# A change to a kernel

A Trainium2 kernel in raw Bass for eight cores. Each change is traced through the code before it is run; then its result is given, and at the end why.

## The inputs

The reference program's inputs, by name, type and shape, before any split over the cores:

~~~text
L0_attn_x: float32 [4, 1024, 128]
L0_attn_ln_w: float32 [128]
L0_attn_ln_b: float32 [128]
L0_attn_W_in: float32 [128, 512]
L0_attn_conv_w: float32 [256, 1, 4]
L0_attn_conv_b: float32 [256]
L0_attn_W_xproj: float32 [256, 136]
L0_attn_W_dt: float32 [8, 256]
L0_attn_b_dt: float32 [256]
L0_attn_A_log: float32 [256, 64]
L0_attn_D: float32 [256]
L0_attn_W_out: float32 [256, 128]
L0_ffn_wqkv: float32 [2, 128, 1536]
L0_ffn_q_scale: float32 [2, 64]
L0_ffn_k_scale: float32 [2, 64]
L0_ffn_wo: float32 [2, 512, 128]
L0_ffn_ln_g: float32 [2, 128]
L0_ffn_ln_b: float32 [2, 128]
L0_ffn_w1: float32 [2, 128, 682]
L0_ffn_b1: float32 [2, 682]
L0_ffn_w2: float32 [2, 341, 128]
L0_ffn_b2: float32 [2, 128]
L0_c: float32 [4, 128]
L0_wmod: float32 [128, 768]
~~~

## The kernel

This version passes the check below. Parts that the changes do not touch are left out, as marked.

~~~python
from contextlib import ExitStack
import numpy as np
import concourse.bass as bass
from concourse import mybir
F32 = mybir.dt.float32
BF16 = mybir.dt.bfloat16
ALU = mybir.AluOpType
ACT = mybir.ActivationFunctionType
AX = mybir.AxisListType.X
P = 128
BATCHES = 4
CORES = 8
PARTS = CORES // BATCHES
L = 1024
BANK = 512
NC2 = L // BANK
D = 128
HALVES = 2
DI = HALVES * P
NS = 64
TAPS = 4
RANK = D // 16
GRP = 32
NG = 2 * NS // GRP
LAYERS = 2
HEADS = 8
DH = 64
WIN = 64
PAIRS = HEADS // 2
INNER = HEADS * DH
HID = int(D * 4 * 2 / 3)
FB = 3
FROWS = [min(P, HID - P * f) for f in range(FB)]
OWN = 9 * WIN
REACH = LAYERS * (WIN + 2)
HALO = 4
LIVE = OWN + HALO
WARM = L - LIVE
OFF = L - OWN
LW = LIVE // NC2
KEPT = L - OWN
assert OWN - REACH + HALO >= KEPT and LIVE % NC2 == 0
AW = OWN + WIN
CW = AW // NC2
A0 = L - AW
NWIN = OWN // WIN
CWIN = CW // WIN
ATILES = AW // P
BLOCKS = 2 * PAIRS
STEPS = NC2 * BLOCKS
CCOLS = [(WIN - HALO, CW), (CW, AW)]
FCOLS = [(WIN, CW), (CW, AW)]
TILES = BANK // P
T_BLOCKS = 4
T_PAIRS = T_BLOCKS // 2
TURNED = T_BLOCKS * P
UPRIGHT = LIVE - TURNED
T0 = L - TURNED
ROWS_B = 4
EARLY = 320
STATES = 3
TURNS = 4
DA_BANK = 4
HT_BANK = 3
UP_BANK = 2
POOL_SERIES = 1
EPS = 1e-5
GELU = "gelu_and_others"
EXP = "exp_and_others"
LOG = "natural_log"
SILU = "silu_and_others"
LOG_EXP = "natural_log_exp_and_others"
LN2 = float(np.log(2.0))
NORM_SHIFT = 20
LN_SLACK = 2e-7
class Steps:
    def __init__(self, eng, sem):
        self.eng, self.sem, self.k = eng, sem, 0
    def done(self, inst):
        inst.then_inc(self.sem, 1)
        self.k += 1
        return self.k
    def wait(self, k=None):
        self.eng.wait_ge(self.sem, self.k if k is None else k)
FFN_IN_ATTN = {7: [("wo", 0, 0)], 8: [("dev", 0, 0)], 9: [("var", 0, 0)], 11: [("norm", 0, 0)]}
FFN_BETWEEN = [[("ag", 0, 0), ("wo", 1, 0), ("ag", 0, 1), ("ag", 0, 2), ("dev", 1, 0), ("w2", 0, 0), ("var", 1, 0)],
               [("ag", 0, 0), ("wo", 1, 0), ("ag", 0, 1), ("dev", 1, 0), ("ag", 0, 2), ("var", 1, 0), ("w2", 0, 0)]]
FFN_IN_PROJ = {0: [("norm", 1, 0)], 1: [("ag", 1, 0)], 3: [("ag", 1, 1)], 4: [("ag", 1, 2)], 6: [("w2", 1, 0)]}
VALUES_AT = {8: (0, 1), 9: (2,), 10: (3,), 11: (4,)}
ACT_NORM_AT = {8: 0, 11: 1, 12: 2}
DVE_NORM_AT = {9: (0, 1), 10: (2, 3), 11: (4,), 12: (5,)}
QUERY_NORMS_AT = 12
INV_AT = (13, 14, 15, 16)
LATE_INV_AT = {1: range(0, 4)}
PREPARE_AT = range(11, 17)
WO_BANKS = (5, 4)
W2_BANKS = (3, 5)
def row_banks(ch, f, last):
    return (0, 1) if f == 1 and (ch == 0 or last) else (6, 7)
VECS = {"ln_w": 1, "ln_b": 1, "c": 1, "flag": 1, "conv_b": HALVES, "D": HALVES, "qk": 4 * LAYERS,
        "ln_g": LAYERS, "ln_b2": LAYERS, "b2": LAYERS, "b1": 2 * FB * LAYERS}
def adaln_block(nc, x, vecs, W_in, conv_w, W_xproj, W_dt, A_log, W_out, wqkv, wo, w1, w2, wmod,
                k_ident, k_centre, k_heads, k_spread, k_mask, k_tables, out):
    b_rows = nc.dram_tensor("b_rows", (NS, L), F32, kind="Internal").ap()
    c_rows = nc.dram_tensor("c_rows", (NS, UPRIGHT), F32, kind="Internal").ap()
    with ExitStack() as ctx:
        def sb(name, shape, dt=F32):
            return ctx.enter_context(nc.sbuf_tensor(name, shape, dt))
        def sem(name):
            return ctx.enter_context(nc.semaphore(name))
        ps = ctx.enter_context(nc.psum_tensor("ps", [P, 8, BANK], F32))
        def banks(first, n=NC2, rows=slice(0, P)):
            return ps[rows, first:first + n, :].rearrange("p a b -> p (a b)")
# ... lines 114 to 140 left out
        ARENA = 35700
        arena = sb("arena", [P, ARENA])
        used = [0]
        def carve(n):
            a = arena[:, used[0]:used[0] + n]
            used[0] += n
            assert used[0] <= ARENA, used[0]
            return a
        def carve3(a, n):
            return carve(a * n).rearrange("p (a n) -> p a n", a=a)
# ... lines 151 to 159 left out
        A = carve3(HALVES, NS)
# ... lines 161 to 163 left out
        diagD = carve3(HALVES, P)
        C_cols = carve3(T_BLOCKS, NS)
        C_up = carve3(NS, UPRIGHT)
        B_row = [carve(L) for _ in range(ROWS_B)]
# ... lines 168 to 171 left out
        du = carve3(HALVES, L)
        dBu = [carve3(HALVES, L) for _ in range(2)] + [u]
        hst_all = carve(STATES * HALVES * LIVE)
        hst = [hst_all[:, k * HALVES * LIVE:(k + 1) * HALVES * LIVE].rearrange("p (a n) -> p a n", a=HALVES)
               for k in range(STATES)]
        bc = carve(L)
        wmod_s = hst_all[:, 0:6 * D]
        convw = hst_all[:, 6 * D:6 * D + P * TAPS]
        dtr = lnB[0:RANK + 1, :]
        spY, spL = dBu[0], dBu[1]
        spT = hst_all[:, 6 * D + P * TAPS:6 * D + P * TAPS + HALVES * L].rearrange("p (a n) -> p a n", a=HALVES)
        LN_TILES = ((P, TILES), (P, TILES), (WIN, CWIN))
        N_SCALED = 6
        def decay(m):
            return banks(DA_BANK + NC2 * m)
        def pair_of(k):
            return slice(2 * k, 2 * k + 2)
        def layer_weights(take):
            return {"qkv": take(3 * INNER), "rot": take(2 * INNER), "o": take(PAIRS * D), "1": take(2 * HID),
                    "2": take(FB * D), "tables": take(4 * AW)}
# ... lines 192 to 194 left out
        def take_first(n):
            taken[0] += n
            return first_weights[:, taken[0] - n:taken[0]]
# ... lines 198 to 216 left out
        nrest = carve(CW)
        nparts = carve(CW // 2).bitcast(BF16)
        nmax = carve3(2, PAIRS)
        qinv = carve3(NWIN + 1, PAIRS)
        ssum = carve3(2, PAIRS)
        srec = carve3(2, PAIRS)
        fdev, fsq = lnB[:, 0:CW], lnB[:, BANK:BANK + CW]
        names = """consts_in mod_in mamba_in attn_in silu_c mod_ps mod_sb consts_ok prep_ok a_ok
            x_in ln_dev ln_sq ln_var_ps ln_eps ln_rstd ln_bc ln_kept hres_ok xn_ok xi_ps conv_ok xc_ps z_ps u_ok zs_ok
            dtr_ps dtr_ok bc_ps bc_ok b_out c_out c_in dt_ps sp_abs sp_y series_ok sp_ok du_ok
            ct_ps ct_ok dbu_ok dbp_ok tail_ok da_ok h_ok hc_ok y_acc ht_ps ht_ok yt_acc y_up silu_z gated gated_t back_ps gated_up
            mix_ps x1_ok batch_ok
            ident16_ok qbd_ok w0_in w1_in w0_ok w1_ok hs_ok v_ps v_ok v_moved qk_ps sq_ok ss_ps halves_ok raw_ok
            norm_log norm_exp norm_min norm_hi norm_rest norm_mid norm_ok inv_ps qcol_ps q_ok k_ok
            sim_ps max_ok exp_ok sum_ok rsum_ok prob_ok pt_ps pt_ok o_ps o_act o_dve wo_ps attn_ok fs_ok
            f_dev f_sq f_kept f_var f_eps f_rstd f_bc f_norm f_in ag_ps g_ok ff_ok w2_ps f_out
            end_ok stored
            vec_step act_step pool_step pool_series marks""".split()
        s = {n: sem(n) for n in names}
        b_in = [sem(f"b_in{k}") for k in range(ROWS_B)]
# ... lines 237 to 245 left out
        def layer_loads(l):
            full = (FB - 1) * P
            return [(w_qkv[l], wqkv[l]), (tables[l], k_tables),
                    (w_o[l], wo[l].rearrange("(a p) n -> p a n", p=P)), (w_1[l], w1[l]),
                    (w_2[l][:, 0:FB - 1, :], w2[l, 0:full].rearrange("(a p) n -> p a n", p=P)),
                    (w_2[l][0:FROWS[-1], FB - 1, :], w2[l, full:HID])]
        N_LOADS = len(layer_loads(0))
        weights_in, weights_ok = [s["w0_in"], s["w1_in"]], [s["w0_ok"], s["w1_ok"]]
        def head_halves(w):
            return w[:, 0:2 * INNER].rearrange("p (h a d) -> p h a d", a=2, d=DH // 2)
        def table(act, name):
            act.sem_inc(s["marks"], 1)
            act.preload_act_table_set(name)
        block = ctx.enter_context(nc.Block())
        @block.sync
        def _(sp):
            for dst, src in norm_loads:
                sp.dma_start(dst, src).then_inc(s["x_in"], 16)
            for dst, src in mod_loads:
                sp.dma_start(dst, src).then_inc(s["mod_in"], 16)
            for dst, src in mamba_loads:
                sp.dma_start(dst, src).then_inc(s["mamba_in"], 16)
            for dst, src in layer_loads(0):
                sp.dma_start(dst, src).then_inc(weights_in[0], 16)
            sp.dma_start(heads[:], k_heads).then_inc(s["consts_in"], 16)
            def b_load(G):
                sp.dma_start(B_row[G % ROWS_B], b_rows[G:G + 1].broadcast_to([P, L])).then_inc(b_in[G % ROWS_B], 16)
            sp.wait_ge(s["bc_ok"], NC2)
            sp.dma_start(b_rows, bc[0:NS]).then_inc(s["b_out"], 16)
            sp.dma_start(c_rows, bc[NS:2 * NS, WARM:T0]).then_inc(s["c_out"], 16)
            sp.wait_ge(s["b_out"], 16)
            for G in range(2):
                b_load(G)
            sp.wait_ge(s["c_out"], 16)
            sp.dma_start(C_up, c_rows.unsqueeze(0).broadcast_to([P, NS, UPRIGHT])).then_inc(s["c_in"], 16)
            for G in range(2, ROWS_B):
                b_load(G)
            for G in range(ROWS_B, NS):
                sp.wait_ge(s["dbu_ok"], HALVES + G - ROWS_B)
                if G > ROWS_B:
                    sp.wait_ge(s["dbp_ok"], HALVES * (G - ROWS_B))
                b_load(G)
            sp.wait_ge(s["batch_ok"], NC2)
            for dst, src in layer_loads(1):
                sp.dma_start(dst, src).then_inc(weights_in[1], 16)
            for l in range(LAYERS):
                sp.wait_ge(s["v_ok"], ATILES * (l + 1) + 2)
                sp.dma_start(vtok[0:WIN, 1:NWIN:2, :], vtok[WIN:P, 0:NWIN - 1:2, :]).then_inc(s["v_moved"], 16)
                sp.dma_start(vtok[WIN:P, 1:NWIN:2, :], vtok[0:WIN, 2:NWIN:2, :]).then_inc(s["v_moved"], 16)
            for ch, (c0, c1) in enumerate(FCOLS):
                sp.wait_ge(s["end_ok"], ch + 1)
                sp.dma_start(out[:, c0 - WIN:c1 - WIN], xT[:, A0 + c0:A0 + c1]).then_inc(s["stored"], 16)
            sp.wait_ge(s["stored"], 16 * NC2)
        @block.tensor
        def _(pe):
            def variances(bank, squares, t0, width, tiles):
                for t in range(tiles):
                    mm = pe.matmul(ps[0:width, bank, t:t + 1], squares[:, t0 + t * width:t0 + (t + 1) * width],
                                   mean_col[:], start=True, stop=True)
                return mm
            def on_all_rows(bank, ch, width, tiles):
                for t in range(tiles):
                    mm = pe.matmul(ps[:, bank, t * width:(t + 1) * width],
                                   rstd[0:width, ch, t:t + 1].broadcast_to([width, P]), ident[0:width, 0:width],
                                   start=True, stop=True)
                return mm
            def deviations(src, waits):
                for ch in range(NC2):
                    pe.wait_ge(*waits[ch])
                    x_ch = src(ch)
                    pe.matmul(ps[:, 4 + ch, 0:x_ch.shape[1]], centre[:], x_ch, start=True, stop=True)\
                        .then_inc(s["ln_dev"], 1)
            def ln_variances(q):
                for ch in range(NC2):
                    pe.wait_ge(s["ln_sq"], NC2 * q + ch + 1)
                    variances(6 + ch, lnB, ch * BANK, *LN_TILES[q]).then_inc(s["ln_var_ps"], 1)
            def ln_roots(q):
                for ch in range(NC2):
                    pe.wait_ge(s["ln_rstd"], NC2 * q + ch + 1)
                    on_all_rows(6 + ch, ch, *LN_TILES[q]).then_inc(s["ln_bc"], 1)
            def chunk(ap, ch, width=BANK, first=0):
                return ap[:, first + ch * width:first + (ch + 1) * width]
            for name in ("ss_ps", "pt_ps", "o_ps"):
# ... lines 329 to 350 left out
            for m in (1, 0):
                pe.wait_ge(s["u_ok"], HALVES - m)
                for ch in range(NC2):
                    mm = pe.matmul(ps[0:RANK, 2 + ch, :], w_x[:, m, 0:RANK], chunk(u[:, m, :], ch),
                                   start=(m == 1), stop=(m == 0), skip_group_check=True)
            mm.then_inc(s["dtr_ps"], 1)
            def bc_rows(ch):
                for m in range(HALVES):
                    mm = pe.matmul(ps[:, 4 + ch, :], w_x[:, m, RANK:], chunk(u[:, m, :], ch),
                                   start=(m == 0), stop=(m == HALVES - 1))
                mm.then_inc(s["bc_ps"], 1)
            def step_rows(m):
                for ch in range(NC2):
                    mm = pe.matmul(ps[:, 2 - 2 * m + ch, :], w_dt[0:RANK + 1, m * P:(m + 1) * P], chunk(dtr, ch),
                                   start=True, stop=True)
                mm.then_inc(s["dt_ps"], 1)
            pe.wait_ge(s["ln_kept"], NC2 * 2)
            bc_rows(0)
            pe.wait_ge(s["dtr_ok"], 1)
            step_rows(0)
            bc_rows(1)
# ... lines 372 to 378 left out
            mm.then_inc(s["z_ps"], 1)
            pe.wait_ge(s["bc_ok"], NC2)
            for m in range(HALVES):
                mm = pe.matmul(ps[:, 4, m * UPRIGHT:(m + 1) * UPRIGHT], w_in[:, DI + m * P:DI + (m + 1) * P],
                               xn[:, TAPS - 1 + WARM:TAPS - 1 + T0], start=(m == 0), stop=True, skip_group_check=True)
            mm.then_inc(s["z_ps"], 1)
            for b in range(T_BLOCKS):
                for m in range(HALVES):
                    mm = pe.matmul(ps[:, 5, b * NS:(b + 1) * NS], u[:, m, T0 + b * P:T0 + (b + 1) * P],
                                   w_x[:, m, RANK + NS:], start=(b == 0 and m == 0), stop=(m == HALVES - 1),
                                   skip_group_check=True)
            mm.then_inc(s["ct_ps"], 1)
            pe.wait_ge(s["du_ok"], HALVES)
            for b in range(T_BLOCKS):
                for m in range(HALVES):
                    pe.matmul(ps[:, b // 2, b % 2 * DI + m * P:b % 2 * DI + (m + 1) * P],
                              u[:, m, T0 + b * P:T0 + (b + 1) * P], diagD[:, m, :],
                              start=(b % 2 == 0 and m == 0), stop=False, skip_group_check=True)
            for m in range(HALVES):
                mm = pe.matmul(ps[:, UP_BANK, m * UPRIGHT:(m + 1) * UPRIGHT], diagD[:, m, :], u[:, m, WARM:T0],
                               start=(m == 0), stop=False, skip_group_check=True)
            mm.then_inc(s["y_acc"], 1)
            def turn_pair(G, k):
                bank = ps[:, HT_BANK if G < NS - 1 or k == 0 else 6, :]
                pe.wait_ge(s["h_ok"], HALVES * (G + 1))
                if G or k:
                    if G < NS - 1 or k == 0:
                        pe.wait_ge(s["ht_ok"], T_PAIRS * G + k)
                for b in range(2):
                    for m in range(HALVES):
                        tokens = slice(UPRIGHT + (2 * k + b) * P, UPRIGHT + (2 * k + b + 1) * P)
                        mm = pe.transpose(bank[:, b * DI + m * P:b * DI + (m + 1) * P], hst[G % STATES][:, m, tokens],
                                          ident[:])
                mm.then_inc(s["ht_ps"], 1)
            def sum_pair(G, k):
                pe.wait_ge(s["ht_ok"], T_PAIRS * G + k + 1)
                pe.matmul(ps[:, k, :], ident[:], turned_C[(T_PAIRS * G + k) % TURNS], start=False, stop=False,
                          skip_group_check=True).then_inc(s["yt_acc"], 1)
            def sum_upright(G):
                pe.wait_ge(s["hc_ok"], G + 1)
                pe.matmul(ps[:, UP_BANK, 0:HALVES * UPRIGHT], ident[:], up_C[G % 2].rearrange("p a n -> p (a n)"),
                          start=False, stop=False, skip_group_check=True).then_inc(s["y_up"], 1)
            for G in range(NS):
                turn_pair(G, 0)
                if G:
                    sum_pair(G - 1, 1)
                    sum_upright(G - 1)
                turn_pair(G, 1)
                sum_pair(G, 0)
            sum_pair(NS - 1, 1)
# ... lines 429 to 449 left out
            def project(l, st):
                ch, j = st // BLOCKS, st % BLOCKS
                c0, c1 = CCOLS[ch]
                col = (j % 2) * INNER + (j // 2) * P
                if j == 0:
                    pe.wait_ge(s["hs_ok"], NC2 * l + ch + 1)
                pe.wait_ge(s["halves_ok"], STEPS * l + st + 1)
                pe.matmul(ps[:, st % 2, 0:c1 - c0], w_qkv[l][:, col:col + P], hs[:, c0:c1], start=True, stop=True)
                pe.matmul(ps[:, 2 + st % 2, 0:c1 - c0], w_rot[l][:, col:col + P], hs[:, c0:c1],
                          start=True, stop=True).then_inc(s["qk_ps"], 1)
            def values(l, t):
                n = ATILES * l + t
                pe.wait_ge(s["v_ok"], n + 1)
                pe.matmul(ps[:, 6 + n % 2, :], hs[:, t * P:(t + 1) * P], w_qkv[l][:, 2 * INNER:],
                          start=True, stop=True).then_inc(s["v_ps"], 1)
            def norms(l, st):
                ch, j = st // BLOCKS, st % BLOCKS
                pe.wait_ge(s["sq_ok"], STEPS * l + st + 3)
                width = CCOLS[ch][1] - CCOLS[ch][0]
                pe.matmul(ps[0:3 * GRP, 4 + ch, 0:width], heads[:, j, :], qsq[:, st % 2, 0:width],
                          start=(j == 0), stop=(j == BLOCKS - 1)).then_inc(s["ss_ps"], 1)
            def query_norms(l, ch):
                pe.wait_ge(s["norm_min"], NC2 * l + ch + 1)
                c0 = CCOLS[ch][0]
                for w in range(max(ch * CWIN, 1), (ch + 1) * CWIN):
                    cols = slice(w * WIN - c0, (w + 1) * WIN - c0)
                    for h in range(2):
                        mm = pe.matmul(ps[h * DH:(h + 1) * DH, 4 + ch, w % CWIN * PAIRS:(w % CWIN + 1) * PAIRS],
                                       ninv[0:2 * BLOCKS, cols], ident[0:2 * BLOCKS, h:2 * BLOCKS:4],
                                       start=True, stop=True)
                mm.then_inc(s["qcol_ps"], 1)
            def inverse(l, f):
                ch, hp = f // PAIRS, f % PAIRS
                pe.wait_ge(s["norm_ok"], NC2 * l + ch + 1)
                if f > 1:
                    pe.wait_ge(s["k_ok"], NC2 * PAIRS * l + f)
                else:
                    pe.wait_ge(s["v_ok"], ATILES * (l + 1) + 2)
                width = CCOLS[ch][1] - CCOLS[ch][0]
                pe.matmul(ps[:, 6 + f % 2, 0:width], unhead[0:3 * GRP, 2 * hp + 1, :], nparts[0:3 * GRP, 0:width],
                          start=True, stop=True).then_inc(s["inv_ps"], 1)
            def scores(l, w):
                n = NWIN * l + w
                pe.wait_ge(s["exp_ok"], n + 1)
                if (w + 1) % CWIN in (0, 1):
                    pe.wait_ge(s["k_ok"], PAIRS * (NC2 * l + (w + 1) // CWIN + 1) + 1)
                pe.matmul(ps[:, n % 2, :], ident16[:], mask[:, min(w, 1), :], start=True, stop=False,
                          skip_group_check=True)
                for hp in range(PAIRS):
                    mm = pe.matmul(ps[:, n % 2, hp * P:(hp + 1) * P], qbd[:, hp, w + 1, :],
                                   kT[:, hp, w * WIN:(w + 2) * WIN], start=False, stop=True, skip_group_check=True)
                mm.then_inc(s["sim_ps"], 1)
            def turn(l, w):
                n = NWIN * l + w
                pe.wait_ge(s["prob_ok"], n + 3)
                pe.wait_ge(s["pt_ok"], n + 1)
                for hp in range(PAIRS):
                    mm = pe.transpose(ps[:, 2 + n % 2, hp * P:(hp + 1) * P], pr[:, n % 2, hp * P:(hp + 1) * P], ident[:])
                mm.then_inc(s["pt_ps"], 1)
            def weigh(l, w):
                n = NWIN * l + w
                pe.wait_ge(s["pt_ok"], n + 3)
                if w % 2:
                    pe.wait_ge(s["v_moved"], 32 * (l + 1))
                for half in ("o_act", "o_dve"):
                    pe.wait_ge(s[half], n + 1)
                for hp in range(PAIRS):
                    mm = pe.matmul(ps[:, 4, hp * P:(hp + 1) * P], vtok[:, w, hp * P:(hp + 1) * P],
                                   pT[:, n % 2, hp * P:(hp + 1) * P], start=True, stop=True)
                mm.then_inc(s["o_ps"], 1)
            def ffn(l, what, ch, f):
                K = NC2 * l + ch
# ... lines 522 to 532 left out
                if what == "dev":
                    pe.wait_ge(s["fs_ok"], K + 1)
                    if ch:
                        pe.wait_ge(s["f_in"], K)
                    pe.matmul(ps[:, 5, 0:width], centre[:], fs[:, c0:c1], start=True, stop=True).then_inc(s["f_dev"], 1)
                if what == "var":
                    pe.wait_ge(s["f_sq"], K + 1)
# ... lines 540 to 544 left out
                if what == "ag":
# ... lines 546 to 555 left out
                    pe.matmul(ps[0:rows, g_bank, 0:width], w_1[l][:, HID + o:HID + o + rows], fin[:, c0:c1],
                              start=True, stop=True).then_inc(s["ag_ps"], 1)
                if what == "w2":
                    for k, rows in enumerate(FROWS):
# ... lines 560 to 603 left out
        def _(act):
            own = Steps(act, s["act_step"])
            def ln_squares(q):
                width, tiles = LN_TILES[q]
                for ch in range(NC2):
                    act.wait_ge(s["ln_dev"], NC2 * q + ch + 1)
                    act.activation(lnB[:, ch * BANK:ch * BANK + width * tiles], ps[:, 4 + ch, 0:width * tiles],
                                   ACT.Square).then_inc(s["ln_sq"], 1)
            def ln_eps(q):
                width, tiles = LN_TILES[q]
                for ch in range(NC2):
                    act.wait_ge(s["ln_var_ps"], NC2 * q + ch + 1)
                    act.activation(ln_var[0:width, ch, 0:tiles], ps[0:width, 6 + ch, 0:tiles], ACT.Identity,
                                   bias=epsv[0:width, 0:1]).then_inc(s["ln_eps"], 1)
# ... lines 618 to 628 left out
            own.done(act.activation(A, A, ACT.Exp))
            own.wait()
            act.mul(A, A, -1.0).then_inc(s["a_ok"], 1)
            def rows_copy(ch):
                act.wait_ge(s["bc_ps"], ch + 1)
                act.copy(bc[:, ch * BANK:(ch + 1) * BANK], ps[:, 4 + ch, :]).then_inc(s["bc_ok"], 1)
            for m in range(HALVES):
                rows_copy(m)
                act.wait_ge(s["dt_ps"], m + 1)
                act.activation(spY[:, m, :], banks(2 - 2 * m), ACT.Abs).then_inc(s["sp_abs"], 1)
                act.wait_ge(s["sp_abs"], m + 1)
                act.activation(spY[:, m, :], spY[:, m, :], ACT.Exp, scale=-1.0).then_inc(s["sp_y"], 1)
            act.wait_ge(s["sp_y"], HALVES)
            table(act, LOG)
            for m in range(HALVES):
                act.activation(spL[:, m, :], spY[:, m, :], ACT.Ln, bias=epsv[:, 1:2]).then_inc(s["sp_ok"], 1)
            act.wait_ge(s["z_ps"], 1)
            act.copy(zt.rearrange("p a n -> p (a n)"), banks(6)).then_inc(s["zs_ok"], 1)
# ... lines 647 to 651 left out
            def decays(G, m):
                if G:
                    act.wait_ge(s["h_ok"], HALVES * (G - 1) + m + 1)
                act.activation(decay(m), steps[:, m, :], ACT.Exp, scale=A[:, m, G:G + 1]).then_inc(s["da_ok"], 1)
            def turned_outputs(G, k):
                n = T_PAIRS * G + k
                bank = ps[:, HT_BANK if G < NS - 1 or k == 0 else 6, :]
                act.wait_ge(s["ht_ps"], n + 1)
                if n >= TURNS:
                    act.wait_ge(s["yt_acc"], n - TURNS + 1)
                for b in range(2):
                    o = act.activation(turned_C[n % TURNS][:, b * DI:(b + 1) * DI], bank[:, b * DI:(b + 1) * DI], ACT.Copy,
                                       scale=C_cols[:, 2 * k + b, G:G + 1])
                o.then_inc(s["ht_ok"], 1)
# ... lines 666 to 688 left out
            def squares(l, st):
                n = STEPS * l + st
                act.wait_ge(s["qk_ps"], n + 1)
                act.wait_ge(s["ss_ps"], n + 1)
                width = CCOLS[st // BLOCKS][1] - CCOLS[st // BLOCKS][0]
                act.activation(qsq[:, st % 2, 0:width], ps[:, st % 2, 0:width], ACT.Square).then_inc(s["sq_ok"], 1)
            def value_copy(l, t):
                n = ATILES * l + t
                act.wait_ge(s["v_ps"], n + 1)
                act.copy(vtok[:, 2 * t, :], ps[:, 6 + n % 2, :]).then_inc(s["v_ok"], 1)
# ... lines 699 to 719 left out
            def exps(l, w):
                n = NWIN * l + w
                act.wait_ge(s["max_ok"], n + 1)
                act.wait_ge(s["prob_ok"], n + 1)
                for hp in range(PAIRS):
                    cols = slice(hp * P, (hp + 1) * P)
                    e = act.activation(ex[:, n % 2, cols], ps[:, n % 2, cols], ACT.Exp, bias=nmax[:, n % 2, hp:hp + 1],
                                       scale=qinv[:, w + 1, hp:hp + 1])
                e.then_inc(s["exp_ok"], 1)
            def turned(l, w):
                n = NWIN * l + w
                act.wait_ge(s["pt_ps"], n + 3)
                act.wait_ge(s["o_ps"], n + 1)
                act.copy(pT[:, n % 2, :], ps[:, 2 + n % 2, :]).then_inc(s["pt_ok"], 1)
            def head_out(l, w):
                act.wait_ge(s["o_ps"], NWIN * l + w + 3)
                act.copy(oT[0:DH, :, w * WIN:(w + 1) * WIN],
                         ps[0:DH, 4, :].rearrange("p (a i) -> p a i", i=P)[:, :, 0:WIN]).then_inc(s["o_act"], 1)
            def ffn(l, what, ch, f):
                K = NC2 * l + ch
# ... lines 740 to 755 left out
            def prepare_weights(l, part):
                if part == 0:
                    act.wait_ge(weights_in[l], 16 * N_LOADS)
                if part < 2:
                    act.copy(head_halves(w_rot[l])[:, :, part, :], head_halves(w_qkv[l])[:, :, 1 - part, :])\
                        .then_inc(weights_ok[l], 1)
                else:
                    t = part - 2
                    act.activation(tables[l][:, t, :], tables[l][:, t, :], ACT.Copy, scale=qv[:, l, t:t + 1])\
                        .then_inc(weights_ok[l], 1)
# ... lines 766 to 806 left out
        def _(dve):
            own = Steps(dve, s["vec_step"])
            def ln_cols(q, ch):
                width, tiles = LN_TILES[q]
                return slice(ch * BANK, ch * BANK + width * tiles)
            def ln_keep(q):
                width, tiles = LN_TILES[q]
                for ch in range(NC2):
                    dve.wait_ge(s["ln_sq"], NC2 * q + ch + 1)
                    dve.tensor_copy(lnA[:, ln_cols(q, ch)], ps[:, 4 + ch, 0:width * tiles]).then_inc(s["ln_kept"], 1)
            def ln_end(q, dst, scale, shift, inc, off=0, chunks=range(NC2)):
                width, tiles = LN_TILES[q]
                n = width * tiles
                for ch in chunks:
# ... lines 821 to 823 left out
                    own.done(dve.tensor_tensor(lnA[:, cols], lnA[:, cols], ps[:, 6 + ch, 0:n], ALU.mult))
                    own.wait()
                    part = dst[:, ch * n:(ch + 1) * n]
                    if ch == 0 and off:
                        own.done(dve.tensor_scalar(part, lnA[:, cols], scale, shift, ALU.mult, ALU.add))
                        own.wait()
                        dve.tensor_scalar(part[:, 0:off], part[:, 0:off], at["flag"], None, ALU.mult).then_inc(s[inc], 1)
                    else:
# ... lines 832 to 842 left out
            for j in range(2):
                one = mod[:, 1 + 3 * j:2 + 3 * j]
                own.done(dve.tensor_scalar(one, one, 1.0, None, ALU.add))
            own.wait()
            ln_end(0, hres, mod[:, 1:2], mod[:, 0:1], "hres_ok")
            for j in range(2):
                g = mod[:, 2 + 3 * j:3 + 3 * j]
                own.done(dve.tensor_scalar(gtmp[:, j, 0:1], g, -1.0, None, ALU.mult))
                own.wait()
                own.done(dve.tensor_tensor(gtmp[:, j, 0:1], gtmp[:, j, 0:1], g, ALU.max))
                own.done(dve.tensor_scalar(gtmp[:, j, 1:2], g, 0.0, 2.0, ALU.is_ge, ALU.mult))
                own.wait()
                own.done(dve.tensor_scalar(gtmp[:, j, 0:1], gtmp[:, j, 0:1], 0.25, None, ALU.max))
                own.wait()
                own.done(dve.scalar_tensor_tensor(gate[:, j:j + 1], gtmp[:, j, 1:2], -1.0, gtmp[:, j, 0:1],
                                                  ALU.add, ALU.mult))
            own.wait()
            dve.wait_ge(s["mamba_in"], 16 * len(mamba_loads))
            cw = convw.rearrange("p (d k) -> p k d", k=TAPS)
            for k in range(TAPS):
                dve.tensor_tensor(w_taps[:, k, :], w_in[:, 0:P], cw[:, k, :], ALU.mult)
            for m in range(HALVES):
                own.done(dve.tensor_scalar(diagD[:, m, :], ident[:], at["D"][:, m:m + 1], None, ALU.mult))
            own.wait()
            dve.sem_inc(s["prep_ok"], 1)
            dve.tensor_copy(ident16[:], ident[:]).then_inc(s["ident16_ok"], 1)
# ... lines 869 to 873 left out
            for k in range(1, TAPS):
                own.wait()
                last = dve.scalar_tensor_tensor(conv[:, k:], xi[:, 0:L - k], conv_cols[:, TAPS - 1 - k:TAPS - k],
                                                conv[:, k:], ALU.mult, ALU.add)
# ... lines 878 to 881 left out
            own.done(dve.memset(dtr, 1.0))
            own.wait()
            dve.wait_ge(s["dtr_ps"], 1)
            dve.tensor_copy(dtr[0:RANK], banks(2, rows=slice(0, RANK))).then_inc(s["dtr_ok"], 1)
            def series(m):
                y, t = spY[:, m, :], spT[:, m, :]
                dve.wait_ge(s["sp_y"], m + 1)
                own.done(dve.tensor_scalar(t, y, -0.25, 1.0 / 3.0, ALU.mult, ALU.add))
                own.wait()
                own.done(dve.tensor_tensor(t, t, y, ALU.mult))
                own.wait()
                own.done(dve.scalar_tensor_tensor(t, t, -0.5, y, ALU.add, ALU.mult))
                own.wait()
                own.done(dve.scalar_tensor_tensor(t, t, 1.0, y, ALU.add, ALU.mult))
            def step_sizes(m):
                t = spT[:, m, :]
                dve.wait_ge(s["sp_ok"], m + 1)
                if m == POOL_SERIES:
                    dve.wait_ge(s["series_ok"], 1)
                    own.done(dve.scalar_tensor_tensor(t, t, 1.0, spY[:, m, :], ALU.add, ALU.mult))
                    own.wait()
                own.done(dve.scalar_tensor_tensor(t, spL[:, m, :], -LN_SLACK, t, ALU.add, ALU.max))
                own.wait()
                raw = banks(2 - 2 * m)
                dve.scalar_tensor_tensor(delta_w[:, m, :], raw[:, 0:WARM], 0.0, t[:, 0:WARM], ALU.max, ALU.add)
                own.done(dve.scalar_tensor_tensor(steps[:, m, WARM:], raw[:, WARM:], 0.0, t[:, WARM:], ALU.max, ALU.add))
            def tails(m):
                last = WARM - 1
                dve.memset(steps[:, m, last:WARM], 0.0)
                dve.tensor_tensor_scan(steps[:, m, last - 1::-1], epsv[:, 1:2].broadcast_to([P, last]),
                                       delta_w[:, m, last:0:-1], 0.0, ALU.mult, ALU.add).then_inc(s["tail_ok"], 1)
            def step_inputs(m):
                for d, first, last in ((delta_w[:, m, :], 0, WARM), (steps[:, m, WARM:OFF], WARM, OFF)):
                    dve.scalar_tensor_tensor(du[:, m, first:last], d, at["flag"], u[:, m, first:last], ALU.mult, ALU.mult)
                dve.tensor_tensor(du[:, m, OFF:], steps[:, m, OFF:], u[:, m, OFF:], ALU.mult).then_inc(s["du_ok"], 1)
            series(0)
            own.wait()
            for m in range(HALVES):
                step_sizes(m)
                own.wait()
                tails(m)
                step_inputs(m)
            dve.wait_ge(s["du_ok"], HALVES)
            dve.wait_ge(b_in[0], 16)
            for m in range(HALVES):
                dve.tensor_tensor(dBu[0][:, m, :], du[:, m, :], B_row[0], ALU.mult).then_inc(s["dbu_ok"], 1)
            def early(G):
                dve.wait_ge(b_in[G % ROWS_B], 16 * (G // ROWS_B + 1))
                if G == 2:
                    dve.wait_ge(s["y_acc"], 1)
                row = B_row[G % ROWS_B][:, 0:EARLY].unsqueeze(1).broadcast_to([P, HALVES, EARLY])
                dve.tensor_tensor(dBu[G % 3][:, :, 0:EARLY], du[:, :, 0:EARLY], row, ALU.mult).then_inc(s["dbu_ok"], 1)
            def reduce(G, m):
                dve.wait_ge(s["dbu_ok"], HALVES + G)
                if G:
                    dve.wait_ge(s["dbp_ok"], HALVES * (G - 1) + m + 1)
                dve.wait_ge(s["da_ok"], HALVES * G + m + 1)
                warm = dBu[G % 3][:, m, 0:WARM]
                return own.done(dve.scalar_tensor_tensor(warm, decay(m)[:, 0:WARM], 1.0, warm, ALU.mult, ALU.mult,
                                                         accum_out=start[:, G % 2, m:m + 1]))
            def scan(G, m, summed):
                own.wait(summed)
                if G >= STATES:
                    dve.wait_ge(s["ht_ps"], T_PAIRS * (G - STATES + 1))
                    dve.wait_ge(s["hc_ok"], G - STATES + 1)
                dve.tensor_tensor_scan(hst[G % STATES][:, m, :], decay(m)[:, WARM:], dBu[G % 3][:, m, WARM:],
                                       start[:, G % 2, m:m + 1], ALU.mult, ALU.add).then_inc(s["h_ok"], 1)
            early(1)
            for G in range(NS):
                summed = reduce(G, 0)
                if G + 2 < NS:
                    early(G + 2)
                scan(G, 0, summed)
                summed = reduce(G, 1)
                scan(G, 1, summed)
            for k in range(T_PAIRS):
                dve.wait_ge(s["silu_z"], 1)
                dve.wait_ge(s["yt_acc"], T_PAIRS * (NS - 1) + k + 1)
                dve.tensor_tensor(gated_t[:, pair_of(k), :].rearrange("p a n -> p (a n)"), ps[:, k, :],
                                  zt[:, pair_of(k), :].rearrange("p a n -> p (a n)"), ALU.mult).then_inc(s["gated_t"], 1)
            dve.wait_ge(s["silu_z"], 2)
            dve.wait_ge(s["y_up"], NS)
            dve.tensor_tensor(zs[:, :, 0:UPRIGHT], ps[:, UP_BANK, 0:HALVES * UPRIGHT].rearrange("p (a n) -> p a n", a=HALVES),
                              zs[:, :, 0:UPRIGHT], ALU.mult).then_inc(s["gated_up"], 1)
            dve.wait_ge(s["back_ps"], 2)
            dve.wait_ge(s["gated"], 1)
# ... lines 968 to 979 left out
            def shift(ch):
                c0, c1 = ch * CW, (ch + 1) * CW
                dve.tensor_copy(hs[0:DH, c0:c1], hf[0:DH, c0:c1])
                c0 = max(c0, 1)
                dve.tensor_copy(hs[DH:P, c0:c1], hf[DH:P, c0 - 1:c1 - 1]).then_inc(s["hs_ok"], 1)
# ... lines 985 to 998 left out
            def norm_piece(l, ch, k):
# ... lines 1000 to 1005 left out
                if k == 1:
                    own.wait()
                    own.done(dve.tensor_tensor(t, t, y, ALU.mult))
                if k == 2:
                    own.wait()
                    own.done(dve.scalar_tensor_tensor(y, t, -3.0, y, ALU.add, ALU.mult))
                if k == 3:
                    own.wait()
                    dve.tensor_scalar(y, y, -0.5, 1e12, ALU.mult, ALU.min).then_inc(s["norm_min"], 1)
                if k == 4:
                    dve.wait_ge(s["norm_hi"], K + 1)
# ... lines 1017 to 1022 left out
            def second_head(l, st):
                ch, j = st // BLOCKS, st % BLOCKS
                q0, (c0, c1) = FCOLS[ch][0], CCOLS[ch]
                rows, win = slice(DH, P), "p (w i) -> p w i"
                dve.wait_ge(s["qbd_ok"], 1)
                dve.wait_ge(s["halves_ok"], STEPS * l + st + 3)
                dve.tensor_tensor(qbd[rows, j // 2, q0 // WIN:c1 // WIN, WIN:],
                                  qcos[rows, st % 2, q0 - c0:c1 - c0].rearrange(win, i=WIN),
                                  qsin[rows, st % 2, q0 - c0:c1 - c0].rearrange(win, i=WIN), ALU.add).then_inc(s["q_ok"], 1)
            def query_norms(l, ch):
                dve.wait_ge(s["qcol_ps"], NC2 * l + ch + 1)
                w0, w1 = max(ch * CWIN, 1), (ch + 1) * CWIN
                own.done(dve.tensor_copy(qinv[:, w0:w1, :], ps[:, 4 + ch, (w0 - ch * CWIN) * PAIRS:CWIN * PAIRS]
                                         .rearrange("p (w a) -> p w a", a=PAIRS)))
            def scaled(l, f):
                ch, hp = f // PAIRS, f % PAIRS
                c0, c1 = CCOLS[ch]
                dve.wait_ge(s["inv_ps"], NC2 * PAIRS * l + f + 1)
                dve.wait_ge(s["raw_ok"], STEPS * l + ch * BLOCKS + 2 * hp + 4)
                kk = kT[:, hp, c0:c1]
                dve.tensor_tensor(kk, kk, ps[:, 6 + f % 2, 0:c1 - c0], ALU.mult).then_inc(s["k_ok"], 1)
            def row_max(l, w):
                n = NWIN * l + w
                dve.wait_ge(s["sim_ps"], n + 1)
                m = nmax[:, n % 2, :]
                own.done(dve.tensor_reduce(m, ps[:, n % 2, :].rearrange("p (a j) -> p a j", j=P), AX, ALU.max,
                                           negate=True))
                own.wait()
                dve.tensor_tensor(m, m, qinv[:, w + 1, :], ALU.mult).then_inc(s["max_ok"], 1)
            def row_sum(l, w):
                n = NWIN * l + w
                dve.wait_ge(s["exp_ok"], n + 3)
                dve.tensor_reduce(ssum[:, n % 2, :], ex[:, n % 2, :].rearrange("p (a j) -> p a j", j=P),
                                  AX, ALU.add).then_inc(s["sum_ok"], 1)
            def row_rec(l, w):
                n = NWIN * l + w
                dve.wait_ge(s["sum_ok"], n + 1)
                dve.wait_ge(s["prob_ok"], n + 1)
                dve.reciprocal(srec[:, n % 2, :], ssum[:, n % 2, :]).then_inc(s["rsum_ok"], 1)
            def head_out(l, w):
                dve.wait_ge(s["o_ps"], NWIN * l + w + 3)
                dve.tensor_copy(oT[DH:P, :, w * WIN:(w + 1) * WIN],
                                ps[DH:P, 4, :].rearrange("p (a i) -> p a i", i=P)[:, :, WIN:]).then_inc(s["o_dve"], 1)
            def ffn(l, what, ch, f):
                K = NC2 * l + ch
# ... lines 1068 to 1155 left out
        def _(pool):
            def layer_norm(q):
                width, tiles = LN_TILES[q]
                for ch in range(NC2):
                    pool.wait_ge(s["ln_eps"], NC2 * q + ch + 1)
                    pool.tensor_tensor(rstd[0:width, ch, 0:tiles], ln_var[0:width, ch, 0:tiles],
                                       minus_half[0:width, 0:1].broadcast_to([width, tiles]), ALU.pow)\
                        .then_inc(s["ln_rstd"], 1)
# ... lines 1164 to 1179 left out
            own = Steps(pool, s["pool_series"])
            pool.wait_ge(s["sp_y"], POOL_SERIES + 1)
            own.done(pool.tensor_scalar(t, y, -0.25, 1.0 / 3.0, ALU.mult, ALU.add))
            own.wait()
            own.done(pool.tensor_tensor(t, t, y, ALU.mult))
            own.wait()
            own.done(pool.tensor_scalar(t, t, 1.0, -0.5, ALU.mult, ALU.add))
            own.wait()
            pool.tensor_tensor(t, t, y, ALU.mult).then_inc(s["series_ok"], 1)
            def inject(G):
                pool.wait_ge(b_in[G % ROWS_B], 16 * (G // ROWS_B + 1))
                for m in range(HALVES):
                    if G >= 3:
                        pool.wait_ge(s["h_ok"], HALVES * (G - 3) + m + 1)
                    pool.tensor_tensor(dBu[G % 3][:, m, EARLY:], du[:, m, EARLY:], B_row[G % ROWS_B][:, EARLY:], ALU.mult)\
                        .then_inc(s["dbp_ok"], 1)
            def upright_outputs(G):
                pool.wait_ge(s["h_ok"], HALVES * (G + 1))
                if G >= 2:
                    pool.wait_ge(s["y_up"], G - 1)
                row = C_up[:, G, :].unsqueeze(1).broadcast_to([P, HALVES, UPRIGHT])
                pool.tensor_tensor(up_C[G % 2], hst[G % STATES][:, :, 0:UPRIGHT], row, ALU.mult).then_inc(s["hc_ok"], 1)
            pool.wait_ge(s["series_ok"], 1)
            pool.wait_ge(s["du_ok"], HALVES)
            inject(1)
            pool.wait_ge(s["y_acc"], 1)
            inject(2)
            pool.wait_ge(s["c_in"], 16)
            for G in range(NS):
                upright_outputs(G)
                if G + 3 < NS:
                    inject(G + 3)
            pool.wait_ge(s["hc_ok"], NS)
            pool.memset(kT[:, :, 0:WIN - HALO], 0.0)
            pool.memset(qbd, 0.0).then_inc(s["qbd_ok"], 1)
# ... lines 1215 to 1232 left out
            def probs(l, w):
                n = NWIN * l + w
                pool.wait_ge(s["rsum_ok"], n + 1)
                pool.wait_ge(s["pt_ps"], n + 1)
                pool.tensor_tensor(pr[:, n % 2, :].rearrange("p (a j) -> p a j", j=P),
                                   ex[:, n % 2, :].rearrange("p (a j) -> p a j", j=P),
                                   srec[:, n % 2, :].unsqueeze(2).broadcast_to([P, PAIRS, P]),
                                   ALU.mult).then_inc(s["prob_ok"], 1)
            def ffn(l, what, ch, f):
                K = NC2 * l + ch
                width = FCOLS[ch][1] - FCOLS[ch][0]
                if what == "var":
                    tiles = width // WIN
                    pool.wait_ge(s["f_eps"], K + 1)
                    pool.tensor_tensor(rstd[0:WIN, ch, 0:tiles], ln_var[0:WIN, ch, 0:tiles],
                                       minus_half[0:WIN, 0:1].broadcast_to([WIN, tiles]), ALU.pow)\
                        .then_inc(s["f_rstd"], 1)
# ... lines 1250 to 1266 left out
def columns(v):
    return np.ascontiguousarray(v.reshape(-1, P).T)
def packed_vectors(a, batch, part):
    half = DH // 2
    qk = []
    for l in range(LAYERS):
        for name in ("L0_ffn_q_scale", "L0_ffn_k_scale"):
            v = a[name][l]
            qk += [np.tile(v, 2), np.tile(np.concatenate([v[half:], v[:half]]), 2)]
# ... lines 1276 to 1295 left out
    own = np.where(j <= i, np.float32(0), no)
# ... lines 1297 to 1314 left out
def kernel(**inputs):
# ... lines 1316 to 1324 left out
    for core in range(CORES):
# ... lines 1326 to 1333 left out
    args = [nc.dram_tensor(n, v.shape, mybir.dt.from_np(v.dtype), kind="ExternalInput").ap()
            for n, v in maps[0].items()]
    y = nc.dram_tensor("out_y", (D, OWN), F32, kind="ExternalOutput").ap()
# ... lines 1337 to 1339 left out
    for core in range(CORES):
# ... lines 1341 to 1348 left out
~~~

## The check

Each version is built for the chip and then run in the instruction-level simulator with its race detector on. The run must end, and the outputs must be finite and agree with the reference within bounds. A version can fail by a data race, a semaphore race, a deadlock, NaN or inf, wrong values, a read of memory that it has not written, or a refusal by the build. The simulator fills memory that was never written with NaN and refuses most reads of bytes that still belong to an earlier tile.

## Change 1, to the kernel above

~~~diff
--- before.py
+++ after.py
@@ -57,7 +57,7 @@
 UPRIGHT = LIVE - TURNED
 T0 = L - TURNED
 ROWS_B = 4
-EARLY = 320
+EARLY = (BANK - HALVES * UPRIGHT) // HALVES
 STATES = 3
 TURNS = 4
 DA_BANK = 4
@@ -178,6 +178,7 @@
         wmod_s = hst_all[:, 0:6 * D]
         convw = hst_all[:, 6 * D:6 * D + P * TAPS]
         dtr = lnB[0:RANK + 1, :]
+        du_ps = ps[:, UP_BANK, HALVES * UPRIGHT:HALVES * (UPRIGHT + EARLY)].rearrange("p (a n) -> p a n", a=HALVES)
         spY, spL = dBu[0], dBu[1]
         spT = hst_all[:, 6 * D + P * TAPS:6 * D + P * TAPS + HALVES * L].rearrange("p (a n) -> p a n", a=HALVES)
         LN_TILES = ((P, TILES), (P, TILES), (WIN, CWIN))
@@ -223,7 +224,7 @@
         fdev, fsq = lnB[:, 0:CW], lnB[:, BANK:BANK + CW]
         names = """consts_in mod_in mamba_in attn_in silu_c mod_ps mod_sb consts_ok prep_ok a_ok
             x_in ln_dev ln_sq ln_var_ps ln_eps ln_rstd ln_bc ln_kept hres_ok xn_ok xi_ps conv_ok xc_ps z_ps u_ok zs_ok
-            dtr_ps dtr_ok bc_ps bc_ok b_out c_out c_in dt_ps sp_abs sp_y series_ok sp_ok du_ok
+            dtr_ps dtr_ok bc_ps bc_ok b_out c_out c_in dt_ps sp_abs sp_y series_ok sp_ok du_ok up_free up_acc
             ct_ps ct_ok dbu_ok dbp_ok tail_ok da_ok h_ok hc_ok y_acc ht_ps ht_ok yt_acc y_up silu_z gated gated_t back_ps gated_up
             mix_ps x1_ok batch_ok
             ident16_ok qbd_ok w0_in w1_in w0_ok w1_ok hs_ok v_ps v_ok v_moved qk_ps sq_ok ss_ps halves_ok raw_ok
@@ -281,9 +282,8 @@
             for G in range(2, ROWS_B):
                 b_load(G)
             for G in range(ROWS_B, NS):
-                sp.wait_ge(s["dbu_ok"], HALVES + G - ROWS_B)
-                if G > ROWS_B:
-                    sp.wait_ge(s["dbp_ok"], HALVES * (G - ROWS_B))
+                sp.wait_ge(s["dbu_ok"], G - ROWS_B + 1)
+                sp.wait_ge(s["dbp_ok"], HALVES * (G - ROWS_B + 1))
                 b_load(G)
             sp.wait_ge(s["batch_ok"], NC2)
             for dst, src in layer_loads(1):
@@ -388,15 +388,17 @@
                                    w_x[:, m, RANK + NS:], start=(b == 0 and m == 0), stop=(m == HALVES - 1),
                                    skip_group_check=True)
             mm.then_inc(s["ct_ps"], 1)
+            pe.wait_ge(s["up_free"], 1)
+            for m in range(HALVES):
+                mm = pe.matmul(ps[:, UP_BANK, m * UPRIGHT:(m + 1) * UPRIGHT], diagD[:, m, :], u[:, m, WARM:T0],
+                               start=(m == 0), stop=False, skip_group_check=True)
+            mm.then_inc(s["up_acc"], 1)
             pe.wait_ge(s["du_ok"], HALVES)
             for b in range(T_BLOCKS):
                 for m in range(HALVES):
-                    pe.matmul(ps[:, b // 2, b % 2 * DI + m * P:b % 2 * DI + (m + 1) * P],
-                              u[:, m, T0 + b * P:T0 + (b + 1) * P], diagD[:, m, :],
-                              start=(b % 2 == 0 and m == 0), stop=False, skip_group_check=True)
-            for m in range(HALVES):
-                mm = pe.matmul(ps[:, UP_BANK, m * UPRIGHT:(m + 1) * UPRIGHT], diagD[:, m, :], u[:, m, WARM:T0],
-                               start=(m == 0), stop=False, skip_group_check=True)
+                    mm = pe.matmul(ps[:, b // 2, b % 2 * DI + m * P:b % 2 * DI + (m + 1) * P],
+                                   u[:, m, T0 + b * P:T0 + (b + 1) * P], diagD[:, m, :],
+                                   start=(b % 2 == 0 and m == 0), stop=False, skip_group_check=True)
             mm.then_inc(s["y_acc"], 1)
             def turn_pair(G, k):
                 bank = ps[:, HT_BANK if G < NS - 1 or k == 0 else 6, :]
@@ -905,6 +907,9 @@
                 raw = banks(2 - 2 * m)
                 dve.scalar_tensor_tensor(delta_w[:, m, :], raw[:, 0:WARM], 0.0, t[:, 0:WARM], ALU.max, ALU.add)
                 own.done(dve.scalar_tensor_tensor(steps[:, m, WARM:], raw[:, WARM:], 0.0, t[:, WARM:], ALU.max, ALU.add))
+                if m == 0:
+                    own.wait()
+                    dve.sem_inc(s["up_free"], 1)
             def tails(m):
                 last = WARM - 1
                 dve.memset(steps[:, m, last:WARM], 0.0)
@@ -918,23 +923,23 @@
             own.wait()
             for m in range(HALVES):
                 step_sizes(m)
-                own.wait()
+                if m:
+                    own.wait()
                 tails(m)
                 step_inputs(m)
             dve.wait_ge(s["du_ok"], HALVES)
-            dve.wait_ge(b_in[0], 16)
-            for m in range(HALVES):
-                dve.tensor_tensor(dBu[0][:, m, :], du[:, m, :], B_row[0], ALU.mult).then_inc(s["dbu_ok"], 1)
+            dve.wait_ge(s["up_acc"], 1)
+            own.done(dve.tensor_copy(du_ps, du[:, :, 0:EARLY]))
+            own.wait()
             def early(G):
                 dve.wait_ge(b_in[G % ROWS_B], 16 * (G // ROWS_B + 1))
                 if G == 2:
                     dve.wait_ge(s["y_acc"], 1)
                 row = B_row[G % ROWS_B][:, 0:EARLY].unsqueeze(1).broadcast_to([P, HALVES, EARLY])
-                dve.tensor_tensor(dBu[G % 3][:, :, 0:EARLY], du[:, :, 0:EARLY], row, ALU.mult).then_inc(s["dbu_ok"], 1)
+                dve.tensor_tensor(dBu[G % 3][:, :, 0:EARLY], du_ps, row, ALU.mult).then_inc(s["dbu_ok"], 1)
             def reduce(G, m):
-                dve.wait_ge(s["dbu_ok"], HALVES + G)
-                if G:
-                    dve.wait_ge(s["dbp_ok"], HALVES * (G - 1) + m + 1)
+                dve.wait_ge(s["dbu_ok"], G + 1)
+                dve.wait_ge(s["dbp_ok"], HALVES * G + m + 1)
                 dve.wait_ge(s["da_ok"], HALVES * G + m + 1)
                 warm = dBu[G % 3][:, m, 0:WARM]
                 return own.done(dve.scalar_tensor_tensor(warm, decay(m)[:, 0:WARM], 1.0, warm, ALU.mult, ALU.mult,
@@ -946,7 +951,8 @@
                     dve.wait_ge(s["hc_ok"], G - STATES + 1)
                 dve.tensor_tensor_scan(hst[G % STATES][:, m, :], decay(m)[:, WARM:], dBu[G % 3][:, m, WARM:],
                                        start[:, G % 2, m:m + 1], ALU.mult, ALU.add).then_inc(s["h_ok"], 1)
-            early(1)
+            for G in range(2):
+                early(G)
             for G in range(NS):
                 summed = reduce(G, 0)
                 if G + 2 < NS:
@@ -1201,7 +1207,8 @@
                 pool.tensor_tensor(up_C[G % 2], hst[G % STATES][:, :, 0:UPRIGHT], row, ALU.mult).then_inc(s["hc_ok"], 1)
             pool.wait_ge(s["series_ok"], 1)
             pool.wait_ge(s["du_ok"], HALVES)
-            inject(1)
+            for G in range(2):
+                inject(G)
             pool.wait_ge(s["y_acc"], 1)
             inject(2)
             pool.wait_ge(s["c_in"], 16)
~~~

### Trace

1. Hunks in order.
 - `EARLY` changes from 320 to a formula.
 - New view `du_ps` in bank `UP_BANK`.
 - New semaphores `up_free` and `up_acc`.
 - SP: new thresholds on `dbu_ok` and `dbp_ok` before `b_load(G)`.
 - PE: the upright D-term matmuls into bank 2 move ahead of the `du_ok` wait, behind `up_free`, and increment `up_acc`. `y_acc` moves to the last matmul on banks 0 and 1.
 - DVE: `step_sizes(0)` ends with a wait and `sem_inc(up_free)`. The loop's `own.wait()` runs only for m=1. The two full multiplies for G=0 become a copy of `du` into `du_ps`. `early` reads `du_ps`. `reduce` has new thresholds. `early(0)` is added.
 - Pool: `inject(0)` is added.

2. Sizes. OWN = 576, LIVE = 580, WARM = 444, TURNED = 512, UPRIGHT = 68, T0 = 512. `EARLY` = (512 - 136) / 2 = 188. `du_ps` covers columns 136 to 512 of bank 2, which is 2 × 188 = 376. The upright sums hold columns 0 to 136 of the same bank. The byte ranges are disjoint and nothing runs past the bank.

3. Is bank 2 free when the upright matmul now starts it? `step_rows(0)` puts raw steps into banks 2 and 3, read by ACT's Abs and by `step_sizes(0)`. The DVE waits for `sp_ok` 1, which ACT increments after the Abs and the Exp that waits on `sp_abs`. Both `raw` reads come before the last `own.done`, and `own.wait()` precedes `sem_inc(s["up_free"], 1)`. The earlier `delta_w` read carries no increment of its own, but it precedes the counted instruction on the strict FIFO DVE queue. `step_sizes(1)` reads banks 0 and 1, which PE touches again only after `du_ok` 2. The early start is ordered.

4. Do the written bits survive? The m=0 matmul with `start=True` clears bank 2's bits. The m=1 matmul overwrites its own 68 columns. The DVE copy waits for `up_acc`, and a VectorE write does not change the bits. `sum_upright` adds only to columns 0 to 136, so it does not alter the numbers in `du_ps`.

5. Is `early` legal? It takes one PSUM input (`du_ps`, fp32) and one SBUF input (the B row), with an SBUF output. The Trainium skill's PSUM page permits at most one PSUM tensor input to a VectorE instruction, so this is allowed. The copy into PSUM is fp32. It waits for `du_ok` 2, so all of `du` is written, and `own.wait()` follows before the first `early`.

6. `step_sizes`, m=0: the removed `own.wait()` is now inside the function, before `tails(0)`. For m=1 the old wait remains. `tails` still reads a finished `delta_w`.

7. Slots of `dBu` for G=0. `dBu[0]` is also `spY`. `early(0)` writes columns 0 to 188 and `inject(0)` columns 188 to 1024. Pool waits for `du_ok` 2, which follows both `step_sizes` calls, and those wait for `sp_ok` 2, ACT's last read of `spY`. `series_ok` covers Pool's own read. Both halves write disjoint columns. `dBu[1]` is `spL`, covered the same way. `dBu[2]` is `u`: `early(2)` and `inject(2)` wait for `y_acc`, which follows all of PE's reads of `u`, the upright ones included.

8. Counts. `early` increments `dbu_ok` once per G, so `early(0)` gives 1; `reduce(G, m)` waits for G+1. `inject` increments `dbp_ok` twice per G; `reduce(0,0)` waits for 1, `reduce(0,1)` for 2, `reduce(30,1)` for 62, `reduce(63,1)` for 128. Total increments are 64 and 128. They match.

9. SP: `b_load(4)` overwrites row 0 after `dbu_ok` 1 and `dbp_ok` 2, when `early(0)` and `inject(0)` have finished. `b_load(63)` waits for 60 and 120, which covers row 59. Each of the two semaphores has one incrementing engine.

10. Could it deadlock? `up_free` needs `sp_ok` 1, which needs ACT's Abs and Ln, fed by `step_rows`, issued earlier on PE. `up_acc` then needs only `up_free`. `y_acc` needs `du_ok` 2. `inject(2)` waits for `y_acc`. `early(0)` and `early(1)` need rows 0 and 1 only. `early(2)` runs after `reduce(0,0)`, which needs `inject(0)` and the first decay. No cycle appears in the printed lines.

11. Reuse by `early(G+2)`: slot (G+2)%3 equals (G-1)%3, whose warm columns were last read by `reduce(G-1,1)`. `scan(G-1,1)` waited on that `summed` value. With the limit at 188, Pool also writes warm columns 188 to 444, after `h_ok` for G-3, which follows both the reduce and the scan of that half. This is ordered.

12. Bank 2 during the long loop: can PE write it while the DVE reads it? `early` now reads `du_ps` for every G. `sum_upright(G)` is `pe.matmul(ps[:, UP_BANK, 0:HALVES * UPRIGHT], ...)` behind `hc_ok` G+1. Both touch bank 2 on all 128 partitions. The Trainium skill's PSUM page says a TensorE write and a VectorE read in one bank and quadrant collide even at disjoint columns, so step 2's disjoint columns do not help.

13. What orders the two? Take G=1. PE issues `turn_pair(1,0)` after `h_ok` 4, then `sum_pair(0,1)`, then `sum_upright(0)`, which waits for `hc_ok` 1. After `scan(1,1)` gives `h_ok` 4, the DVE runs `reduce(2,0)` and then `early(4)`. `early(4)` waits only for `b_in[0]` at 32; its `y_acc` wait is for G == 2. Row 4's load waited for `dbu_ok` 1 and `dbp_ok` 2, with no link to `y_up`.

14. Does `reduce(2,0)` close it indirectly? It waits for `dbp_ok` 5, from `inject(2)`, issued before any upright output. Its `da_ok` 5 comes from ACT. `decays(2,0)` waits for `h_ok` 3, and any `turned_outputs` work ahead of it on ACT would give at most a `ht_ps` link. ACT's issue loop is left out, but the printed `ht_ps` increment from `turn_pair(1,0)` comes before `sum_upright(0)` in PE order, so it proves nothing about that matmul. `y_up` is awaited only by Pool's `upright_outputs` and by the DVE after the loop.

15. A middle trip, G=30: `sum_upright(29)` follows `turn_pair(30,0)`, behind `h_ok` 62. `early(33)` follows `reduce(31,0)`. That reduce needs `inject(31)`, which came after `upright_outputs(28)`, whose `y_up` wait is 27. So by that wait uprights up to 26 are ordered before it, and 27 to 29 are not. In the other direction, `sum_upright(29)` needs `hc_ok` 30, hence `h_ok` 60, which says nothing about `early(33)`. The pair is unordered. Last trips: `early(63)` runs in trip 61 beside `sum_upright(59)`, with the same gap.

16. Before the change no DVE instruction in this loop touched bank 2; the DVE read it only after `y_up` reached `NS`. The collision is new.

17. Weighing: counts, slots, bits, operand rules and start-up order close. The one open fault is the unordered PE write and DVE read of bank 2, recurring almost every trip. The forecast is a data race in the form of a PSUM bank conflict, first possible around `sum_upright(0)` and the `early` calls beside it. The remaining doubt is whether the checker orders accesses by bank or only by bytes.

Verdict before the run: it fails with a data race (chance of passing: 17 in 100).

### Result

The version failed with a data race.

~~~text
PsumBankConflict: PSUM bank conflict (core 0): PE WRITE(ps) and the earlier DVE READ(ps) both use PSUM bank 2, partitions 0-31, and nothing orders them: the earlier instruction is DVE instruction #81 and engine PE is only synchronized with DVE instructions through #79.
Prior Instruction I-3793 : DVE TensorTensor wait:S[b_in0]>=32 out=[dt.float32@arena_set+26539:[[35700, 128], [1024, 2], [1, 188]]] in=[dt.float32@ps_set+1160:[[4096, 128], [1, 376]], dt.float32@arena_set+13359:[[35700, 128], [0, 2], [1, 188]]] op=AluOpType.mult  update:S[dbu_ok]++1
Current Instruction I-420 :  PE Matmult wait:S[hc_ok]>=1 out=[dt.float32@ps_set+1024:[[4096, 128], [1, 136]]] in=[dt.float32@arena_set+3208:[[35700, 128], [1, 136]], dt.float32@ident_set:[[128, 128], [1, 128]]] start_tensor_calc=False stop_tensor_calc=False tile_size=(128, 128) tile_position=(0, 0)  update:S[y_up]++1
~~~

## Trying a fix

Step 13 found this: I-420 is `sum_upright(0)`, DVE #81 is `early(4)`, and PE's knowledge ends at #79, `scan(1,1)`. A repair can put `y_up` G - 3 before `early(G)`; `h_ok` already orders the other side, and no bank is free for `du_ps`.

~~~diff
--- before.py
+++ after.py
@@ -936,4 +936,6 @@
                 if G == 2:
                     dve.wait_ge(s["y_acc"], 1)
+                if G > 3:
+                    dve.wait_ge(s["y_up"], G - 3)
                 row = B_row[G % ROWS_B][:, 0:EARLY].unsqueeze(1).broadcast_to([P, HALVES, EARLY])
                 dve.tensor_tensor(dBu[G % 3][:, :, 0:EARLY], du_ps, row, ALU.mult).then_inc(s["dbu_ok"], 1)
~~~

`early(G)` now follows `sum_upright(G-4)`, and `sum_upright(G-3)` follows `turn_pair(G-2,0)`, hence `scan(G-2,1)` and `early(G)`. Every pair on bank 2 is ordered. The new risk is a deadlock: the wait needs `turned_outputs(G-4,1)`, which ACT's left-out loop must issue before `decays(G-1,0)`. That order is likely, since `decays` waits only one trip back. A later fault hidden by the first remains a smaller doubt. Chance of passing: 85 in 100.

The patched version passed the check.

The run confirms the patch and shows that the guess at ACT's left-out order brought no deadlock; the patched version was not run on a chip. The wait cures the fault, with `h_ok` ordering the other side. It gives up letting `early(G)` run ahead of `sum_upright(G-4)`; the larger `inject` share and `du_ps` stay. The same wait could stand in the trip loop, before `early(G + 2)`.

## Why change 1 failed

The rule, stated by the message and by the Trainium skill's PSUM page, is that two engines may not use one bank and quadrant unordered, even at disjoint columns. Before the change, the recurrence loop's DVE work did not touch bank 2, so PE's upright sums met no DVE access there.

A chip would be harmed whenever the two overlap: the PSUM page reports collision errors and wrong data for colliding readers (this kernel on a chip: not run).

The trace in hindsight. The forecast was right. Steps 12 and 13 decided it, and step 13 named the very pair.

Step 10 is too narrow in "`up_acc` then needs only `up_free`": PE's queue also stops earlier at `pe.wait_ge(s["bc_ok"], NC2)`, though ACT brings `bc_ok` to 2 before it gives `sp_ok` 1, so that wait adds no deadlock. Step 16 is false in "the DVE read it only after `y_up` reached `NS`": the `dtr` copy and `step_sizes(0)` read `banks(2)` long before.

Step 15's "27 to 29 are not" looks at Pool's wait alone and leaves out ACT's issue loop, whose `ht_ps` waits might order some of them. The failing result settles step 14's doubt for the first pair only: nothing there ordered the two engines. The patched version's pass shows that no second fault lay behind it for the check.

To carry over. When a loop operand is moved into the unused columns of a PSUM bank, check every other engine's access to that bank for an order in both directions, since accesses to disjoint columns of one bank and quadrant still collide when they overlap in time.
